# A change to a kernel

A Trainium2 kernel in raw Bass. Each change is traced through the code before it is run; then its result is given, and at the end why.

## The inputs

From the reference program:

~~~python
kernel_name = 'mk_adj_resnorm_d1_adj_r2_959adb'
_drawn_inputs = setup_inputs
def setup_inputs(seed: int=0):
    np.random.seed(seed)
    _w = jnp.asarray
    def _rec_inputs():
        import jax
        import jax.numpy as jnp
        _gk = jax.random.key(seed)
        x = -0.0002928 + 1 * jax.random.normal(jax.random.fold_in(_gk, 1), (8, 1024, 128), jnp.float32)
        _a = jax.random.bernoulli(jax.random.fold_in(_gk, 2), 0.015625, (8, 1024, 1024))
        adj = _a.astype(jnp.int32)
        return (x, adj)
    x, adj = _rec_inputs()
    def _L0_gnn_setup():
        import jax, jax.numpy as jnp
        import numpy as np
        LEAKY_SLOPE = 0.2
        NEG_INF = -9000000000000000.0
        def _edge_scores(h, a_k):
            e = jnp.einsum('bid,bjd->bij', h * a_k[:, 0], h)
            return jax.nn.leaky_relu(e, negative_slope=LEAKY_SLOPE)
        key = jax.random.key(seed)
        k1, k2, k3, k4, k5, k6 = jax.random.split(key, 6)
        B, N, D = (32, 256, 128)
        hidden = jax.random.normal(k1, (B, N, D), dtype=jnp.float32)
        adj = jax.random.randint(k2, (B, N, N), 0, 5, dtype=jnp.int32)
        a_0 = jax.random.normal(k3, (D, 1), dtype=jnp.float32)
        a_1 = jax.random.normal(k4, (D, 1), dtype=jnp.float32)
        a_2 = jax.random.normal(k5, (D, 1), dtype=jnp.float32)
        a_3 = jax.random.normal(k6, (D, 1), dtype=jnp.float32)
        return {'hidden': hidden, 'adj': adj, 'a_0': a_0, 'a_1': a_1, 'a_2': a_2, 'a_3': a_3}
    _L0_gnn_all = _L0_gnn_setup()
    _L0_gnn_in = {k: v for k, v in _L0_gnn_all.items() if k in ('a_0', 'a_1', 'a_2', 'a_3')}
    del _L0_gnn_all
    return {'x': x, 'adj': adj, 'L0_gnn_a_0': _L0_gnn_in['a_0'], 'L0_gnn_a_1': _L0_gnn_in['a_1'], 'L0_gnn_a_2': _L0_gnn_in['a_2'], 'L0_gnn_a_3': _L0_gnn_in['a_3']}
def setup_inputs(seed=0):
    import zlib
    import numpy as np
    out = dict(_drawn_inputs(seed))
    spreads = {}
    factors = {}
    for name, (base, spread) in spreads.items():
        noise = np.random.default_rng([zlib.crc32(name.encode()), seed]).standard_normal(out[name].shape)
        drawn = base * np.exp(spread * noise) if base else spread * noise
        out[name] = jnp.asarray(drawn.astype(out[name].dtype))
    for name, factor in factors.items():
        out[name] = (out[name] * factor).astype(out[name].dtype)
    return out
~~~

## The kernel

This version passes the check below.

~~~python
import concourse.bass as bass
from concourse import mybir
from contextlib import ExitStack
F32 = mybir.dt.float32
F16 = mybir.dt.float16
BF16 = mybir.dt.bfloat16
I32 = mybir.dt.int32
ALU = mybir.AluOpType
ACT = mybir.ActivationFunctionType
AX_X = mybir.AxisListType.X
AX_XY = mybir.AxisListType.XY
P = 128
SLOPE = 0.2
NEG_INF = -9000000000000000.0
EPS = 1e-05
BANK = 512
KINDS = 4
X_SCALE = 2.0 ** 9
AX_SCALE = 2.0 ** 6
A_LIMIT = 8.0
E_SCALE = X_SCALE * AX_SCALE
P_SCALE = 2.0 ** 10
NO_EDGE = 2.0 ** 70
MAX_LIMIT = 1e15
VAR_LIMIT = 1e30
WARM_UP = 7
WARM_GAP = 7
ADJ_SLOTS = 6
MASK_SLOTS = 6
X_SLOTS = 3
ROW_SLOTS = 3
Q = 4
Y_SLOTS = 3 * Q
PREP_FIRST = (0, 2)
PREP = (-1, 2)
PE_MASKED = 0
PLAIN = 3
def gnn_layer(nc, x, adj, a_all, out):
    B, N, D = x.shape
    T = N // P
    xd = x.rearrange("b (t p) d -> b p t d", p=P)
    adjd = adj.rearrange("b (t p) j -> b t p j", p=P)
    outd = out.rearrange("b (t p) d -> b t p d", p=P)
    ctx = ExitStack()
    with ctx:
        def sb(name, shape, dt=F32):
            return ctx.enter_context(nc.sbuf_tensor(name, shape, dt))
        def ps(name, shape, dt=F32):
            return ctx.enter_context(nc.psum_tensor(name, shape, dt))
        def sem(name):
            return ctx.enter_context(nc.semaphore(name))
        ident = sb("ident", [P, P])
        a_cols = sb("a_cols", [P, KINDS])
        g_x = sb("g_x", [P, T, D])
        g_hT = sb("g_hT", [P, N])
        g_ahT = sb("g_ahT", [P, KINDS, P])
        g_adj = sb("g_adj", [P, N], I32)
        g_is_kind = sb("g_is_kind", [P, KINDS, N], I32)
        g_sloped = sb("g_sloped", [P, N])
        g_leaky = sb("g_leaky", [P, N])
        g_scores = sb("g_scores", [P, N])
        g_probs = sb("g_probs", [P, N])
        g_probsT = sb("g_probsT", [P, T, P])
        g_small = sb("g_small", [P, 16])
        g_stats = sb("g_stats", [P, 6])
        g_y = sb("g_y", [P, D])
        g_o = sb("g_o", [P, D])
        ident_zeroed = sem("ident_zeroed")
        ident_ready = sem("ident_ready")
        a_loaded = sem("a_loaded")
        g_x_loaded = sem("g_x_loaded")
        g_adj_loaded = sem("g_adj_loaded")
        g_xT_ready = sem("g_xT_ready")
        g_hT_ready = sem("g_hT_ready")
        g_ahT_ready = sem("g_ahT_ready")
        g_dve_done = sem("g_dve_done")
        g_edges_ready = sem("g_edges_ready")
        g_sloped_ready = sem("g_sloped_ready")
        g_leaky_ready = sem("g_leaky_ready")
        g_selected = sem("g_selected")
        g_negmax_ready = sem("g_negmax_ready")
        g_probs_ready = sem("g_probs_ready")
        g_probsT_ready = sem("g_probsT_ready")
        g_probsT_copied = sem("g_probsT_copied")
        g_out_ready = sem("g_out_ready")
        g_var_ready = sem("g_var_ready")
        g_std_ready = sem("g_std_ready")
        g_o_ready = sem("g_o_ready")
        g_stored = sem("g_stored")
        g_negmax = g_small[:, 0:1]
        g_sum = g_small[:, 1:2]
        g_rsum = g_small[:, 2:3]
        g_meanvar = g_small[:, 3:5]
        g_vareps = g_small[:, 5:6]
        g_std = g_small[:, 6:7]
        g_rstd = g_small[:, 7:8]
        G = B * T
        QUADS = G // Q
        XW = 2 * D + 16
        x_raw = sb("x_raw", [P, X_SLOTS, T, D + 1])
        xs = sb("xs", [P, T, D])
        x_pair = sb("x_pair", [P, 2, T, XW], F16)
        a_0 = sb("a_0", [P, 1])
        a_factor = sb("a_factor", [P, 1])
        warm = sb("warm", [P, BANK], BF16)
        hT = sb("hT", [P, 2, 4, N], F16)
        adj_in = sb("adj_in", [P, ADJ_SLOTS, N], I32)
        mask = sb("mask", [P, MASK_SLOTS, N], BF16)
        ident_bf = sb("ident_bf", [P, P], BF16)
        sloped = sb("sloped", [P, 2, N])
        neg_scores = sb("neg_scores", [P, ROW_SLOTS, N])
        row_min = sb("row_min", [P, G])
        probs = sb("probs", [P, ROW_SLOTS, N])
        pT_hi = sb("pT_hi", [P, 2, N], F16)
        pT_lo = sb("pT_lo", [P, 2, N], F16)
        y = sb("y", [P, Y_SLOTS, D + 4])
        stats = sb("stats", [P, Y_SLOTS, 6])
        mean_var = sb("mean_var", [P, Y_SLOTS, 2])
        eps_part = sb("eps_part", [P, Y_SLOTS])
        std_inv = sb("std_inv", [P, Y_SLOTS])
        neg_mean = sb("neg_mean", [P, Y_SLOTS])
        shift = sb("shift", [P, Y_SLOTS])
        variance = sb("variance", [P, G])
        power = sb("power", [P, Q])
        y_out = sb("y_out", [P, 2, Q, D])
        ones = sb("ones", [P, 1])
        faults = sb("faults", [P, 3 * G + 2])
        fault_count = sb("fault_count", [P, 1])
        fault_flag = sb("fault_flag", [1, 1], I32)
        ps_edge = ps("ps_edge", [P, 2, N])
        ps_trans = ps("ps_trans", [P, T, P])
        ps_out = ps("ps_out", [P, BANK])
        ps_prep = ps("ps_prep", [P, BANK])
        ps_edges = ps_edge[:, 0, :]
        consts_ready = sem("consts_ready")
        ones_ready = sem("ones_ready")
        a_0_loaded = sem("a_0_loaded")
        factor_ready = sem("factor_ready")
        warm_ready = sem("warm_ready")
        first_loaded = [sem(f"first_loaded{k}") for k in range(2)]
        x_loaded = [sem(f"x_loaded{k}") for k in range(X_SLOTS)]
        adj_loaded = [sem(f"adj_loaded{k}") for k in range(ADJ_SLOTS)]
        xs_ready = sem("xs_ready")
        x_high_ready = sem("x_high_ready")
        x_split = sem("x_split")
        pair_landed = [sem(f"pair_landed{k}") for k in range(2)]
        prepT_ready = sem("prepT_ready")
        prep_high_ready = sem("prep_high_ready")
        prep_rest_ready = sem("prep_rest_ready")
        prep_scaled_ready = sem("prep_scaled_ready")
        hT_ready = sem("hT_ready")
        first_adj_loaded = [sem(f"first_adj_loaded{k}") for k in range(2)]
        first_high_ready = sem("first_high_ready")
        first_rest_ready = sem("first_rest_ready")
        first_tile_ready = sem("first_tile_ready")
        mask_ready = sem("mask_ready")
        edges_ready = sem("edges_ready")
        sloped_ready = sem("sloped_ready")
        masked_ready = sem("masked_ready")
        scores_ready = sem("scores_ready")
        probs_ready = sem("probs_ready")
        pT_ready = sem("pT_ready")
        hi_ready = sem("hi_ready")
        lo_ready = sem("lo_ready")
        last_pT_ready = sem("last_pT_ready")
        last_hi_ready = sem("last_hi_ready")
        last_lo_ready = sem("last_lo_ready")
        pv_ready = sem("pv_ready")
        y_ready = sem("y_ready")
        stats_ready = sem("stats_ready")
        moments_ready = sem("moments_ready")
        eps_ready = sem("eps_ready")
        variance_ready = sem("variance_ready")
        std_ready = sem("std_ready")
        neg_mean_ready = sem("neg_mean_ready")
        shift_ready = sem("shift_ready")
        last_out_ready = sem("last_out_ready")
        last_stored = [sem(f"last_stored{k}") for k in range(3)]
        out_ready = sem("out_ready")
        out_stored = [sem(f"out_stored{k}") for k in range(2)]
        faults_step = sem("faults_step")
        faults_ready = sem("faults_ready")
        faults_summed = sem("faults_summed")
        flag_ready = sem("flag_ready")
        block = ctx.enter_context(nc.Block())
        adjg = adj.rearrange("b (t p) j -> (b t) p j", p=P)
        outq = out.rearrange("b (q s p) d -> (b q) p s d", p=P, s=Q)
        def general_sync(sp):
            sp.sem_inc(g_stored, 16)
            with sp.Fori(0, B) as b:
                sp.wait_ge(g_o_ready, b * T + 1)
                sp.dma_start(g_x[:, :, :], xd[bass.ds(b, 1)].rearrange("a p t d -> (a p) t d")).then_inc(g_x_loaded, 16)
                with sp.Fori(0, T) as t:
                    sp.wait_ge(g_ahT_ready, b * T + t + 1)
                    sp.dma_start(g_adj[:, :], adjd[bass.ds(b, 1), bass.ds(t, 1)].rearrange("a c p j -> (a c p) j")).then_inc(g_adj_loaded, 16)
                    sp.wait_ge(g_o_ready, b * T + t + 2)
                    sp.dma_start(outd[bass.ds(b, 1), bass.ds(t, 1)].rearrange("a c p d -> (a c p) d"), g_o[:, :]).then_inc(g_stored, 16)
            sp.wait_ge(g_stored, 16 * B * T + 16)
        def general_tensor(pe):
            pe.sem_inc(g_probsT_ready, 1)
            with pe.Fori(0, B) as b:
                pe.wait_ge(g_x_loaded, b * 16 + 16)
                pe.wait_ge(g_probsT_copied, b * T + 1)
                for t in range(T):
                    last = pe.transpose(ps_trans[:, t, :], g_x[:, t, :], ident[:, :])
                last.then_inc(g_xT_ready, 1)
                pe.wait_ge(g_hT_ready, b + 1)
                pe.nop(nofuse=True)
                with pe.Fori(0, T) as t:
                    pe.wait_ge(g_ahT_ready, b * T + t + 2)
                    for k in range(KINDS):
                        pe.wait_ge(g_leaky_ready, (b * T + t) * KINDS + k + 1)
                        for c in range(0, N, BANK):
                            last = pe.matmul(ps_edges[:, c:c + BANK], g_ahT[:, k, :], g_hT[:, c:c + BANK],
                                             start=True, stop=True)
                        last.then_inc(g_edges_ready, 1)
                    pe.wait_ge(g_probs_ready, b * T + t + 1)
                    for j in range(T):
                        last = pe.transpose(ps_trans[:, j, :], g_probs[:, j * P:(j + 1) * P], ident[:, :])
                    last.then_inc(g_probsT_ready, 1)
                    pe.wait_ge(g_probsT_copied, b * T + t + 2)
                    for j in range(T):
                        last = pe.matmul(ps_out[:, 0:D], g_probsT[:, j, :], g_x[:, j, :],
                                         start=(j == 0), stop=(j == T - 1))
                    last.then_inc(g_out_ready, 1)
        def general_scalar(act):
            with act.Fori(0, B * T) as g:
                for k in range(KINDS):
                    act.wait_ge(g_edges_ready, g * KINDS + k + 1)
                    act.wait_ge(g_leaky_ready, g * KINDS + k + 1)
                    act.activation(g_sloped[:, :], ps_edges[:, :], ACT.Copy, scale=SLOPE).then_inc(g_sloped_ready, 1)
                act.wait_ge(g_negmax_ready, g + 1)
                act.wait_ge(g_probsT_ready, g + 1)
                act.activation(g_probs[:, :], g_scores[:, :], ACT.Exp, bias=g_negmax,
                               accum_out=g_sum).then_inc(g_probs_ready, 1)
                act.wait_ge(g_var_ready, g + 1)
                act.activation(g_std, g_vareps, ACT.Sqrt).then_inc(g_std_ready, 1)
        def general_vector(dve):
            for credited in (g_o_ready, g_ahT_ready, g_leaky_ready, g_probsT_copied):
                dve.sem_inc(credited, 1)
            with dve.Fori(0, B) as b:
                dve.wait_ge(g_xT_ready, b + 1)
                dve.tensor_copy(g_hT[:, :], ps_trans[:, :, :].rearrange("p t d -> p (t d)")).then_inc(g_hT_ready, 1)
                dve.wait_ge(g_hT_ready, b + 1)
                dve.nop(nofuse=True)
                with dve.Fori(0, T) as t:
                    g = b * T + t
                    STEPS = 5
                    dve.wait_ge(g_adj_loaded, g * 16 + 16)
                    dve.memset(g_scores[:, :], NEG_INF)
                    for k in range(KINDS):
                        dve.tensor_scalar(g_ahT[:, k, :], g_hT[:, bass.ds(t * P, P)], a_cols[:, k:k + 1], None, ALU.mult)
                        last = dve.tensor_scalar(g_is_kind[:, k, :], g_adj[:, :], float(k + 1), None, ALU.is_equal)
                    last.then_inc(g_ahT_ready, 1)
                    dve.wait_ge(g_ahT_ready, g + 2)
                    for k in range(KINDS):
                        dve.wait_ge(g_sloped_ready, g * KINDS + k + 1)
                        dve.tensor_tensor(g_leaky[:, :], ps_edges[:, :], g_sloped[:, :], ALU.max).then_inc(g_leaky_ready, 1)
                        dve.wait_ge(g_leaky_ready, g * KINDS + k + 2)
                        dve.nop(nofuse=True)
                        dve.copy_predicated(g_scores[:, :], g_is_kind[:, k, :], g_leaky[:, :]).then_inc(g_selected, 1)
                        dve.wait_ge(g_selected, g * KINDS + k + 1)
                    dve.tensor_reduce(g_negmax, g_scores[:, :], axis=AX_X, op=ALU.max, negate=True).then_inc(g_negmax_ready, 1)
                    dve.wait_ge(g_probsT_ready, g + 2)
                    dve.tensor_copy(g_probsT[:, :, :], ps_trans[:, :, :]).then_inc(g_probsT_copied, 1)
                    dve.reciprocal(g_rsum, g_sum).then_inc(g_dve_done, 1)
                    dve.wait_ge(g_out_ready, g + 1)
                    dve.wait_ge(g_dve_done, g * STEPS + 1)
                    dve.scalar_tensor_tensor(g_y[:, :], ps_out[:, 0:D], g_rsum,
                                             g_x[:, bass.ds(t, 1), :].rearrange("p a d -> p (a d)"),
                                             op0=ALU.mult, op1=ALU.add).then_inc(g_dve_done, 1)
                    dve.wait_ge(g_dve_done, g * STEPS + 2)
                    dve.bn_stats(g_stats[:, :], g_y[:, :]).then_inc(g_dve_done, 1)
                    dve.wait_ge(g_dve_done, g * STEPS + 3)
                    dve.nop(nofuse=True)
                    dve.bn_aggr(g_meanvar, g_stats[:, :]).then_inc(g_dve_done, 1)
                    dve.wait_ge(g_dve_done, g * STEPS + 4)
                    dve.tensor_scalar(g_vareps, g_meanvar[:, 1:2], EPS, None, ALU.add).then_inc(g_var_ready, 1)
                    dve.wait_ge(g_std_ready, g + 1)
                    dve.reciprocal(g_rstd, g_std).then_inc(g_dve_done, 1)
                    dve.wait_ge(g_dve_done, g * STEPS + 5)
                    dve.wait_ge(g_stored, g * 16 + 16)
                    dve.tensor_scalar(g_o[:, :], g_y[:, :], g_meanvar[:, 0:1], g_rstd,
                                      ALU.subtract, ALU.mult).then_inc(g_o_ready, 1)
        def wait_x(eng, b):
            if b == 0:
                for k in range(2):
                    eng.wait_ge(first_loaded[k], 16)
            else:
                eng.wait_ge(x_loaded[b % X_SLOTS], 16 * (b // X_SLOTS + (1 if b % X_SLOTS else 0)))
        def load_adj(sp, g):
            if g >= ADJ_SLOTS:
                sp.wait_ge(mask_ready, g - ADJ_SLOTS + 1)
            s = g % ADJ_SLOTS
            sp.dma_start(adj_in[:, s, :], adjg[g]).then_inc(adj_loaded[s], 16)
        def load_first_half(eng, k):
            h = slice(k * Q, (k + 1) * Q)
            eng.dma_start(x_raw[:, 0, h, 0:D], xd[0, :, h, :]).then_inc(first_loaded[k], 16)
        def load_first_adj(eng, k):
            c = slice(k * BANK, (k + 1) * BANK)
            eng.dma_start(adj_in[:, 0, c], adjg[0][:, c]).then_inc(first_adj_loaded[k], 16)
        def load_x(sp, b):
            if b >= X_SLOTS:
                sp.wait_ge(y_ready, (b - X_SLOTS + 1) * T)
            s = b % X_SLOTS
            sp.dma_start(x_raw[:, s, :, 0:D], xd[b]).then_inc(x_loaded[s], 16)
        def store_out(sp, i):
            sp.wait_ge(out_ready, i + 1)
            sp.dma_start(outq[i], y_out[:, i % 2, :, :]).then_inc(out_stored[i % 2], 16)
        def prep_place(h):
            if h == 1:
                return ps_trans[:, 0:Q, :].rearrange("p t d -> p (t d)")
            return ps_prep[:, :]
        def prepare_transposes(pe, h):
            b, k = h // 2, h % 2
            if b == 0:
                pe.wait_ge(first_loaded[k], 16)
            else:
                wait_x(pe, b)
            if h >= 2:
                pe.wait_ge(hT_ready, h)
            for s in range(Q):
                last = pe.transpose(prep_place(h)[:, s * P:(s + 1) * P], x_raw[:, b % X_SLOTS, Q * k + s, 0:D], ident[:, :])
            last.then_inc(prepT_ready, 1)
        def prep_step(h):
            b, k = h // 2, h % 2
            return T * (b - 1) + (PREP_FIRST[k] if b == 1 else PREP[k])
        def prepare_high(act, h):
            b, half = h // 2, slice(h % 2 * BANK, (h % 2 + 1) * BANK)
            act.wait_ge(prepT_ready, h + 1)
            act.activation(hT[:, b % 2, 0, half], ps_prep[:, :], ACT.Copy, scale=X_SCALE).then_inc(prep_high_ready, 1)
        def prepare_rest(dve, h):
            b, half = h // 2, slice(h % 2 * BANK, (h % 2 + 1) * BANK)
            dve.wait_ge(prep_high_ready, h - 1)
            dve.scalar_tensor_tensor(hT[:, b % 2, 1, half], ps_prep[:, :], X_SCALE, hT[:, b % 2, 0, half],
                                     op0=ALU.mult, op1=ALU.subtract).then_inc(prep_rest_ready, 1)
        def prepare_scaled(act, h):
            b, half = h // 2, slice(h % 2 * BANK, (h % 2 + 1) * BANK)
            act.wait_ge(prep_rest_ready, h - 1)
            act.activation(hT[:, b % 2, 2, half], ps_prep[:, :], ACT.Copy, scale=a_factor[:, 0:1]).then_inc(prep_scaled_ready, 1)
        def prepare_scaled_rest(dve, h):
            b, half = h // 2, slice(h % 2 * BANK, (h % 2 + 1) * BANK)
            dve.wait_ge(prep_scaled_ready, h - 1)
            dve.scalar_tensor_tensor(hT[:, b % 2, 3, half], ps_prep[:, :], a_factor[:, 0:1], hT[:, b % 2, 2, half],
                                     op0=ALU.mult, op1=ALU.subtract).then_inc(hT_ready, 1)
        def first_part(first, end):
            h = first // BANK
            return prep_place(h)[:, first - h * BANK:end - h * BANK]
        def first_high(act, kind, first, end):
            scale = X_SCALE if kind == 0 else a_factor[:, 0:1]
            return act.activation(hT[:, 0, kind, first:end], first_part(first, end), ACT.Copy, scale=scale)
        def first_rest(dve, kind, first, end):
            scale = X_SCALE if kind == 0 else a_factor[:, 0:1]
            return dve.scalar_tensor_tensor(hT[:, 0, kind + 1, first:end], first_part(first, end), scale,
                                            hT[:, 0, kind, first:end], op0=ALU.mult, op1=ALU.subtract)
        def scale_first_x(pool):
            wait_x(pool, 0)
            pool.tensor_scalar(xs[:, :, :], x_raw[:, 0, :, 0:D], X_SCALE, 1.0, ALU.mult, ALU.mult).then_inc(xs_ready, 1)
        def high_first_x(act):
            wait_x(act, 0)
            act.activation(x_pair[:, 0, :, D:2 * D], x_raw[:, 0, :, 0:D], ACT.Copy, scale=X_SCALE).then_inc(x_high_ready, 1)
        def rest_first_x(pool, k):
            half = slice(Q * k, Q * k + Q)
            pool.wait_ge(x_high_ready, 1)
            pool.wait_ge(xs_ready, 1)
            pool.tensor_tensor(x_pair[:, 0, half, 0:D], xs[:, half, :], x_pair[:, 0, half, D:2 * D],
                               ALU.subtract).then_inc(x_split, 1)
        def turn_x(sp, b):
            sp.wait_ge(hT_ready, 2 * b + 2)
            if b >= 2:
                sp.wait_ge(pv_ready, (b - 1) * T)
            for part in range(2):
                sp.dma_start_transpose(x_pair[:, b % 2, :, (1 - part) * D:(2 - part) * D],
                                       hT[:, b % 2, part, :]).then_inc(pair_landed[b % 2], 16)
        def make_first_mask(pool, k):
            c = slice(k * BANK, (k + 1) * BANK)
            pool.wait_ge(first_adj_loaded[k], 16)
            return pool.tensor_scalar(mask[:, 0, c], adj_in[:, 0, c], -1.0, NO_EDGE, ALU.add, ALU.mult)
        def make_mask(pool, g):
            pool.wait_ge(adj_loaded[g % ADJ_SLOTS], 16 * (g // ADJ_SLOTS + (1 if g % ADJ_SLOTS else 0)))
            if g in range(MASK_SLOTS, MASK_SLOTS + PLAIN):
                pool.wait_ge(edges_ready, g - MASK_SLOTS + 1)
            if g >= MASK_SLOTS + PLAIN:
                pool.wait_ge(masked_ready, g - MASK_SLOTS - PLAIN + 1)
            pool.tensor_scalar(mask[:, g % MASK_SLOTS, :], adj_in[:, g % ADJ_SLOTS, :], -1.0, NO_EDGE,
                               ALU.add, ALU.mult).then_inc(mask_ready, 1)
        def masked_on_pe(g):
            return N if g < PLAIN or g == G - 1 else PE_MASKED
        def add_mask(pool, g):
            c = masked_on_pe(g)
            pool.wait_ge(sloped_ready, g + 1)
            pool.wait_ge(mask_ready, g + 1)
            pool.tensor_tensor(sloped[:, g % 2, c:N], sloped[:, g % 2, c:N], mask[:, g % MASK_SLOTS, c:N],
                               ALU.add).then_inc(masked_ready, 1)
        def edges(pe, g):
            b, t = g // T, g % T
            z = ps_edge[:, g % 2, :]
            if g == 0:
                pe.wait_ge(first_tile_ready, 1)
            else:
                pe.wait_ge(hT_ready, 2 * b + 2)
            if g >= 2:
                pe.wait_ge(scores_ready, g - 1)
            rows = slice(t * P, (t + 1) * P)
            covered = masked_on_pe(g)
            def product(kind, m, start, stop):
                for c in range(0, N, BANK):
                    last = pe.matmul(z[:, c:c + BANK], hT[:, b % 2, kind, rows], hT[:, b % 2, m, c:c + BANK],
                                     start=start, stop=stop)
                return last
            def mask_part(stop):
                pe.wait_ge(mask_ready, g + 1)
                for c in range(0, covered, BANK):
                    end = min(c + BANK, covered)
                    last = pe.matmul(z[:, c:end], ident_bf[:, :], mask[:, g % MASK_SLOTS, c:end], start=False, stop=stop)
                return last
            product(2, 0, True, False)
            product(2, 1, False, False)
            if covered == N:
                product(3, 0, False, False)
                last = mask_part(True)
            else:
                last = product(3, 0, False, True)
            last.then_inc(edges_ready, 1)
        def slope(act, g):
            act.wait_ge(edges_ready, g + 1)
            act.activation(sloped[:, g % 2, :], ps_edge[:, g % 2, :], ACT.Relu,
                           scale=(1.0 - SLOPE) / SLOPE).then_inc(sloped_ready, 1)
        def merge(dve, g):
            if masked_on_pe(g) == N:
                dve.wait_ge(sloped_ready, g + 1)
            else:
                dve.wait_ge(masked_ready, g - PLAIN + 1)
            if g >= ROW_SLOTS:
                dve.wait_ge(probs_ready, g - ROW_SLOTS + 1)
            dve.tensor_tensor_reduce(out=neg_scores[:, g % ROW_SLOTS, :], in0=ps_edge[:, g % 2, :], in1=sloped[:, g % 2, :],
                                     scale=-1.0 / E_SCALE, scalar=3.0e38, op0=ALU.add, op1=ALU.min,
                                     accum_out=row_min[:, g:g + 1]).then_inc(scores_ready, 1)
        def exponentials(act, g):
            act.wait_ge(scores_ready, g + 1)
            if g >= ROW_SLOTS:
                act.wait_ge(pT_ready, 2 * (g - ROW_SLOTS) + 2)
            act.activation(probs[:, g % ROW_SLOTS, :], neg_scores[:, g % ROW_SLOTS, :], ACT.Exp, bias=row_min[:, g:g + 1],
                           scale=-1.0).then_inc(probs_ready, 1)
        def transposes(pe, g):
            pe.wait_ge(probs_ready, g + 1)
            if g == 0:
                pe.wait_ge(hT_ready, 2)
            for j in range(T):
                if g >= 1 and j % Q == 0:
                    pe.wait_ge(lo_ready, 2 * (g - 1) + j // Q + 1)
                last = pe.transpose(ps_trans[:, j, :], probs[:, g % ROW_SLOTS, j * P:(j + 1) * P], ident[:, :])
                if j % Q == Q - 1:
                    last.then_inc(pT_ready, 1)
        def split_high(act, g):
            if g >= 2:
                act.wait_ge(pv_ready, g - 1)
            for k in range(2):
                half = slice(k * BANK, (k + 1) * BANK)
                act.wait_ge(pT_ready, 2 * g + k + 1)
                act.activation(pT_hi[:, g % 2, half], ps_trans[:, k * Q:(k + 1) * Q, :].rearrange("p t d -> p (t d)"),
                               ACT.Copy, scale=P_SCALE).then_inc(hi_ready, 1)
        def split_rest(dve, g):
            for k in range(2):
                half = slice(k * BANK, (k + 1) * BANK)
                dve.wait_ge(hi_ready, 2 * g + k + 1)
                dve.scalar_tensor_tensor(pT_lo[:, g % 2, half],
                                         ps_trans[:, k * Q:(k + 1) * Q, :].rearrange("p t d -> p (t d)"), P_SCALE,
                                         pT_hi[:, g % 2, half], op0=ALU.mult, op1=ALU.subtract).then_inc(lo_ready, 1)
        def last_transposes(pe, g):
            pe.wait_ge(probs_ready, g + 1)
            pe.wait_ge(scores_ready, g + 1)
            for k in range(2):
                for j in range(k * Q, (k + 1) * Q):
                    last = pe.transpose(ps_edge[:, g % 2, j * P:(j + 1) * P], probs[:, g % ROW_SLOTS, j * P:(j + 1) * P],
                                        ident[:, :])
                last.then_inc(last_pT_ready, 1)
        def last_high(act, g, k):
            half = slice(k * BANK, (k + 1) * BANK)
            act.wait_ge(last_pT_ready, 2 * (g - G + 2) + k + 1)
            act.wait_ge(pv_ready, g - 1)
            act.activation(pT_hi[:, g % 2, half], ps_edge[:, g % 2, half], ACT.Copy, scale=P_SCALE).then_inc(last_hi_ready, 1)
        def last_rest(dve, g, k):
            half = slice(k * BANK, (k + 1) * BANK)
            dve.wait_ge(last_hi_ready, 2 * (g - G + 2) + k + 1)
            dve.scalar_tensor_tensor(pT_lo[:, g % 2, half], ps_edge[:, g % 2, half], P_SCALE, pT_hi[:, g % 2, half],
                                     op0=ALU.mult, op1=ALU.subtract).then_inc(last_lo_ready, 1)
        def gather_place(g):
            return ps_prep if g in (G - 3, G - 1) else ps_out
        def gather(pe, g):
            b = g // T
            if g % T == 0:
                if b == 0:
                    pe.wait_ge(x_split, 2)
                else:
                    pe.wait_ge(pair_landed[b % 2], 32 * ((b + 1) // 2))
            place = gather_place(g)
            if g < G - 2:
                pe.wait_ge(lo_ready, 2 * g + 2)
            if g >= G - 2:
                pe.wait_ge(y_ready, g - 1)
            elif g >= 1 and g != G - 3:
                pe.wait_ge(y_ready, g)
            for j in range(T):
                if g >= G - 2 and j % Q == 0:
                    pe.wait_ge(last_lo_ready, 2 * (g - G + 2) + j // Q + 1)
                pj = slice(j * P, (j + 1) * P)
                pe.matmul(place[:, 0:D + 1], pT_hi[:, g % 2, pj], x_pair[:, b % 2, j, D:2 * D + 1],
                          start=(j == 0), stop=False)
                pe.matmul(place[:, 0:D], pT_hi[:, g % 2, pj], x_pair[:, b % 2, j, 0:D], start=False, stop=False)
                last = pe.matmul(place[:, 0:D + 1], pT_lo[:, g % 2, pj], x_pair[:, b % 2, j, D:2 * D + 1],
                                 start=False, stop=(j == T - 1))
            last.then_inc(pv_ready, 1)
        def residual(dve, g):
            b, t = g // T, g % T
            if g >= Y_SLOTS:
                dve.wait_ge(out_ready, g // Q - 2)
            dve.wait_ge(pv_ready, g + 1)
            dve.scalar_tensor_tensor(y[:, g % Y_SLOTS, 0:D + 1], x_raw[:, b % X_SLOTS, t, :],
                                     gather_place(g)[:, D:D + 1], gather_place(g)[:, 0:D + 1], op0=ALU.mult, op1=ALU.add).then_inc(y_ready, 1)
        def statistics(dve, g):
            dve.wait_ge(y_ready, g + 1)
            dve.bn_stats(stats[:, g % Y_SLOTS, :], y[:, g % Y_SLOTS, 0:D]).then_inc(stats_ready, 1)
        def moments(dve, g):
            dve.wait_ge(stats_ready, g + 1)
            dve.bn_aggr(mean_var[:, g % Y_SLOTS, :], stats[:, g % Y_SLOTS, :]).then_inc(moments_ready, 1)
        def eps_parts(dve, g, count):
            rows = slice(g % Y_SLOTS, g % Y_SLOTS + count)
            dve.wait_ge(y_ready, g + count)
            dve.scalar_tensor_tensor(eps_part[:, rows], y[:, rows, D], EPS, y[:, rows, D],
                                     op0=ALU.mult, op1=ALU.mult).then_inc(eps_ready, 1)
        def variances(dve, n, g, count):
            rows = slice(g % Y_SLOTS, g % Y_SLOTS + count)
            dve.wait_ge(moments_ready, g + count)
            dve.wait_ge(eps_ready, n + 1)
            dve.tensor_tensor(variance[:, g:g + count], mean_var[:, rows, 1], eps_part[:, rows], ALU.add).then_inc(variance_ready, 1)
        def inverse_std(pool, n, g, count):
            rows = slice(g % Y_SLOTS, g % Y_SLOTS + count)
            pool.wait_ge(variance_ready, n + 1)
            pool.tensor_tensor(std_inv[:, rows], variance[:, g:g + count], power[:, 0:count], ALU.pow).then_inc(std_ready, 1)
        def shifts(pool, n, g, count):
            rows = slice(g % Y_SLOTS, g % Y_SLOTS + count)
            pool.tensor_scalar(neg_mean[:, rows], mean_var[:, rows, 0], -1.0, 1.0, ALU.mult, ALU.mult).then_inc(neg_mean_ready, 1)
            pool.wait_ge(std_ready, n + 1)
            pool.wait_ge(neg_mean_ready, n + 1)
            pool.tensor_tensor(shift[:, rows], neg_mean[:, rows], std_inv[:, rows], ALU.mult).then_inc(shift_ready, 1)
        def normalise(act, n, g):
            k = g // Q % 2
            act.wait_ge(shift_ready, n + 1)
            if g >= 2 * Q:
                act.wait_ge(out_stored[k], 16 * (g // (2 * Q)))
            r = g % Y_SLOTS
            return act.activation(y_out[:, k, g % Q, :], y[:, r, 0:D], ACT.Identity, bias=shift[:, r:r + 1],
                                  scale=std_inv[:, r:r + 1])
        def normalise_last(dve, n, g):
            k = g // Q % 2
            dve.wait_ge(std_ready, n + 1)
            dve.wait_ge(out_stored[k], 16 * (g // (2 * Q)))
            r = g % Y_SLOTS
            dve.tensor_scalar(y_out[:, k, g % Q, :], y[:, r, 0:D], mean_var[:, r, 0:1], std_inv[:, r:r + 1],
                              ALU.subtract, ALU.mult).then_inc(last_out_ready, 1)
        def needs_general(eng):
            eng.wait_ge(flag_ready, 1)
            return eng.value_load(fault_flag[0:1, 0:1]) != 0
        @block.sync
        def _(sp):
            sp.dma_start(a_0[:, :], a_all[0]).then_inc(a_0_loaded, 16)
            load_first_half(sp, 1)
            load_first_adj(sp, 1)
            for g in range(1, 4):
                load_adj(sp, g)
            load_x(sp, 1)
            for g in range(4, ADJ_SLOTS):
                load_adj(sp, g)
            load_x(sp, 2)
            for k in range(KINDS):
                sp.dma_start(a_cols[:, k:k + 1], a_all[k]).then_inc(a_loaded, 16)
            for g in range(ADJ_SLOTS, G):
                load_adj(sp, g)
                if g % T == 0 and g // T - 1 in range(1, B - 1):
                    turn_x(sp, g // T - 1)
                if g % T == 4 and g // T + 1 in range(X_SLOTS, B):
                    load_x(sp, g // T + 1)
                if g % Q == 3 and g >= 5 * Q:
                    store_out(sp, g // Q - 5)
            turn_x(sp, B - 1)
            for i in range(QUADS - 5, QUADS - 1):
                store_out(sp, i)
            sp.wait_ge(out_ready, QUADS)
            sp.dma_start(outq[QUADS - 1][:, 0:2, :], y_out[:, 1, 0:2, :]).then_inc(last_stored[0], 16)
            sp.wait_ge(last_out_ready, 2)
            sp.dma_start(outq[QUADS - 1][:, 3, :], y_out[:, 1, 3, :]).then_inc(last_stored[2], 16)
            sp.wait_ge(out_stored[0], 16 * QUADS // 2)
            sp.wait_ge(out_stored[1], 16 * (QUADS // 2 - 1))
            general_needed = needs_general(sp)
            for k in range(3):
                sp.wait_ge(last_stored[k], 16)
            with sp.If(general_needed):
                general_sync(sp)
        @block.gpsimd
        def _(pool):
            pool.memset(ident[:, :], 0.0).then_inc(ident_zeroed, 1)
            pool.memset(power[:, :], -0.5)
            pool.memset(ones[:, :], 1.0)
            pool.wait_ge(ident_zeroed, 1)
            pool.affine_select(out=ident[:, :], in_=ident[:, :], compare_op=ALU.not_equal, fill=1.0, base=0,
                               pattern=[[-1, P]], channel_multiplier=1).then_inc(ident_ready, 1)
            pool.wait_ge(ident_ready, 1)
            pool.tensor_copy(ident_bf[:, :], ident[:, :]).then_inc(consts_ready, 1)
            pool.memset(x_pair[:, :, :, 2 * D:2 * D + 2], X_SCALE)
            pool.memset(x_raw[:, :, :, D:D + 1], 0.0)
            pool.memset(faults[:, 3 * G + 1:3 * G + 2], float(G)).then_inc(ones_ready, 1)
            scale_first_x(pool)
            make_first_mask(pool, 0)
            make_first_mask(pool, 1).then_inc(mask_ready, 1)
            make_mask(pool, 1)
            make_mask(pool, 2)
            for k in range(2):
                rest_first_x(pool, k)
            make_mask(pool, 3)
            make_mask(pool, 4)
            for g in range(G):
                if g % Q == 2 and g >= Q:
                    inverse_std(pool, g // Q - 1, g - Q - 2, Q)
                if g % Q == 3 and g >= Q:
                    shifts(pool, g // Q - 1, g - Q - 3, Q)
                if g + 3 < G - 1:
                    add_mask(pool, g + 3)
                if g + 5 < G:
                    make_mask(pool, g + 5)
            inverse_std(pool, QUADS - 1, G - Q, 2)
            shifts(pool, QUADS - 1, G - Q, 2)
            inverse_std(pool, QUADS, G - 2, 1)
            inverse_std(pool, QUADS + 1, G - 1, 1)
        @block.tensor
        def _(pe):
            def keep_warm(count):
                for _ in range(count):
                    pe.matmul(ps_out[:, :], warm[:, 0:P], warm[:, :], start=True, stop=True)
            pe.wait_ge(warm_ready, 1)
            keep_warm(WARM_UP)
            pe.wait_ge(ident_ready, 1)
            for h in range(2):
                prepare_transposes(pe, h)
            keep_warm(WARM_GAP)
            pe.wait_ge(consts_ready, 1)
            edges(pe, 0)
            edges(pe, 1)
            edges(pe, 2)
            transposes(pe, 0)
            pe.wait_ge(ones_ready, 1)
            for g in range(G):
                for h in range(2, 2 * B):
                    if g == prep_step(h):
                        prepare_transposes(pe, h)
                if g + 3 < G:
                    edges(pe, g + 3)
                if g + 1 < G - 2:
                    transposes(pe, g + 1)
                elif g + 1 < G:
                    last_transposes(pe, g + 1)
                gather(pe, g)
            pe.wait_ge(faults_ready, 1)
            pe.matmul(ps_out[0:1, 0:1], fault_count[:, :], ones[:, :], start=True, stop=True).then_inc(faults_summed, 1)
            with pe.If(needs_general(pe)):
                general_tensor(pe)
        @block.scalar
        def _(act):
            load_first_half(act, 0)
            load_first_adj(act, 0)
            act.wait_ge(prepT_ready, 1)
            first_high(act, 0, 0, BANK)
            act.wait_ge(factor_ready, 1)
            first_high(act, 2, 0, P).then_inc(first_high_ready, 1)
            act.wait_ge(prepT_ready, 2)
            first_high(act, 0, BANK, N).then_inc(first_high_ready, 1)
            act.wait_ge(first_rest_ready, 1)
            first_high(act, 2, P, BANK).then_inc(first_high_ready, 1)
            act.wait_ge(first_tile_ready, 1)
            first_high(act, 2, BANK, N).then_inc(first_high_ready, 1)
            high_first_x(act)
            slope(act, 0)
            slope(act, 1)
            exponentials(act, 0)
            slope(act, 2)
            split_high(act, 0)
            exponentials(act, 1)
            for g in range(G):
                for h in range(2, 2 * B):
                    if g == prep_step(h):
                        prepare_high(act, h)
                    if g == prep_step(h) + 1:
                        prepare_scaled(act, h)
                if g + 3 < G:
                    slope(act, g + 3)
                if g + 1 < G - 2:
                    split_high(act, g + 1)
                elif g + 1 < G:
                    for k in range(2):
                        last_high(act, g + 1, k)
                if g + 2 < G - 1:
                    exponentials(act, g + 2)
                if g + 3 == G - 1:
                    exponentials(act, g + 3)
                if g >= Q + 3:
                    done = normalise(act, (g - 3) // Q - 1, g - Q - 3)
                    if g % Q == 2:
                        done.then_inc(out_ready, 1)
            for s in range(G - Q - 3, G - 2):
                done = normalise(act, s // Q, s)
                if s in (G - Q - 1, G - 3):
                    done.then_inc(out_ready, 1)
            act.wait_ge(last_out_ready, 1)
            act.dma_start(outq[QUADS - 1][:, 2, :], y_out[:, 1, 2, :]).then_inc(last_stored[1], 16)
            with act.If(needs_general(act)):
                general_scalar(act)
        @block.vector
        def _(dve):
            dve.memset(warm[:, :], 0.0).then_inc(warm_ready, 1)
            dve.wait_ge(a_0_loaded, 16)
            dve.tensor_scalar(a_factor[:, :], a_0[:, :], SLOPE * AX_SCALE, 1.0, ALU.mult, ALU.mult).then_inc(factor_ready, 1)
            dve.wait_ge(factor_ready, 1)
            dve.tensor_reduce(faults[:, 3 * G:3 * G + 1], a_0[:, :], axis=AX_X, op=ALU.max, apply_absolute_value=True)
            dve.wait_ge(first_high_ready, 1)
            first_rest(dve, 0, 0, BANK)
            first_rest(dve, 2, 0, P).then_inc(first_rest_ready, 1)
            dve.wait_ge(first_high_ready, 2)
            first_rest(dve, 0, BANK, N).then_inc(first_tile_ready, 1)
            dve.wait_ge(first_high_ready, 3)
            first_rest(dve, 2, P, BANK)
            dve.wait_ge(first_high_ready, 4)
            first_rest(dve, 2, BANK, N).then_inc(hT_ready, 2)
            merge(dve, 0)
            merge(dve, 1)
            for g in range(G):
                for h in range(2, 2 * B):
                    if g == prep_step(h) + 1:
                        prepare_rest(dve, h)
                    if g == prep_step(h) + 2:
                        prepare_scaled_rest(dve, h)
                if g < G - 2:
                    split_rest(dve, g)
                else:
                    for k in range(2):
                        last_rest(dve, g, k)
                if g in range(1, G - 1):
                    residual(dve, g - 1)
                if g >= 2:
                    moments(dve, g - 2)
                if g in range(1, G - 1):
                    statistics(dve, g - 1)
                if g % Q == 0 and g >= Q:
                    eps_parts(dve, g - Q, Q)
                if g % Q == 1 and g >= Q:
                    variances(dve, g // Q - 1, g - Q - 1, Q)
                if g + 2 < G - 1:
                    merge(dve, g + 2)
                if g + 3 == G - 1:
                    merge(dve, g + 3)
            eps_parts(dve, G - Q, 2)
            variances(dve, QUADS - 1, G - Q, 2)
            dve.tensor_scalar(faults[:, 3 * G:3 * G + 1], faults[:, 3 * G:3 * G + 1], A_LIMIT, None, ALU.is_ge)
            dve.tensor_scalar(faults[:, 0:G], row_min[:, :], MAX_LIMIT, None, ALU.is_ge)
            residual(dve, G - 2)
            statistics(dve, G - 2)
            eps_parts(dve, G - 2, 1)
            moments(dve, G - 2)
            variances(dve, QUADS, G - 2, 1)
            dve.tensor_scalar(faults[:, G:2 * G], row_min[:, :], -MAX_LIMIT, None, ALU.is_le)
            residual(dve, G - 1)
            statistics(dve, G - 1)
            eps_parts(dve, G - 1, 1)
            moments(dve, G - 1)
            variances(dve, QUADS + 1, G - 1, 1)
            normalise_last(dve, QUADS, G - 2)
            dve.wait_ge(variance_ready, QUADS + 2)
            dve.tensor_scalar(faults[:, 2 * G:3 * G], variance[:, :], VAR_LIMIT, -1.0, ALU.is_lt, ALU.mult).then_inc(faults_step, 1)
            normalise_last(dve, QUADS + 1, G - 1)
            dve.wait_ge(faults_step, 1)
            dve.tensor_reduce(fault_count[:, :], faults[:, :], axis=AX_X, op=ALU.add).then_inc(faults_ready, 1)
            dve.wait_ge(faults_summed, 1)
            dve.tensor_copy(fault_flag[:, :], ps_out[0:1, 0:1]).then_inc(flag_ready, 1)
            with dve.If(needs_general(dve)):
                dve.wait_ge(a_loaded, 16 * KINDS)
                general_vector(dve)
def kernel(x, adj, L0_gnn_a_0, L0_gnn_a_1, L0_gnn_a_2, L0_gnn_a_3):
    import numpy as np
    import concourse.bacc as bacc
    from concourse.bass_utils import run_bass_kernel_spmd
    given = {"x": x, "adj": adj, "a_0": L0_gnn_a_0, "a_1": L0_gnn_a_1, "a_2": L0_gnn_a_2, "a_3": L0_gnn_a_3}
    nc = bacc.Bacc("TRN2", target_bir_lowering=False, num_devices=1)
    arrays, aps = {}, {}
    for name, a in given.items():
        a = np.ascontiguousarray(a)
        arrays[f"in_{name}"] = a
        aps[name] = nc.dram_tensor(f"in_{name}", a.shape, mybir.dt.from_np(a.dtype), kind="ExternalInput").ap()
    out = nc.dram_tensor("out", arrays["in_x"].shape, mybir.dt.from_np(arrays["in_x"].dtype), kind="ExternalOutput").ap()
    gnn_layer(nc, aps["x"], aps["adj"], [aps[f"a_{k}"] for k in range(4)], out)
    r = run_bass_kernel_spmd(nc, [arrays], core_ids=[0])
    return r.results[0]["out"]
~~~

## The check

Each version is built for the chip and then run in the instruction-level simulator with its race detector on. The run must end, and the outputs must be finite and agree with the reference within bounds. A version can fail by a data race, a semaphore race, a deadlock, NaN or inf, wrong values, a read of memory that it has not written, or a refusal by the build. The simulator fills memory that was never written with NaN and refuses most reads of bytes that still belong to an earlier tile.

## Change 1, to the kernel above

~~~diff
--- before.py
+++ after.py
@@ -171,6 +171,7 @@
         moments_ready = sem("moments_ready")
         eps_ready = sem("eps_ready")
         variance_ready = sem("variance_ready")
+        last_variance_ready = sem("last_variance_ready")
         std_ready = sem("std_ready")
         neg_mean_ready = sem("neg_mean_ready")
         shift_ready = sem("shift_ready")
@@ -498,9 +499,9 @@
             if g < G - 2:
                 pe.wait_ge(lo_ready, 2 * g + 2)
             if g >= G - 2:
-                pe.wait_ge(y_ready, g - 1)
+                pe.wait_ge(eps_ready, g - 1)
             elif g >= 1 and g != G - 3:
-                pe.wait_ge(y_ready, g)
+                pe.wait_ge(eps_ready, g)
             for j in range(T):
                 if g >= G - 2 and j % Q == 0:
                     pe.wait_ge(last_lo_ready, 2 * (g - G + 2) + j // Q + 1)
@@ -524,19 +525,22 @@
         def moments(dve, g):
             dve.wait_ge(stats_ready, g + 1)
             dve.bn_aggr(mean_var[:, g % Y_SLOTS, :], stats[:, g % Y_SLOTS, :]).then_inc(moments_ready, 1)
-        def eps_parts(dve, g, count):
+        def eps_parts(dve, g):
+            r = g % Y_SLOTS
+            dve.wait_ge(y_ready, g + 1)
+            dve.scalar_tensor_tensor(eps_part[:, r:r + 1], y[:, r, D:D + 1], EPS, gather_place(g)[:, D:D + 1],
+                                     op0=ALU.mult, op1=ALU.mult).then_inc(eps_ready, 1)
+        def variances(eng, g, count, signal):
             rows = slice(g % Y_SLOTS, g % Y_SLOTS + count)
-            dve.wait_ge(y_ready, g + count)
-            dve.scalar_tensor_tensor(eps_part[:, rows], y[:, rows, D], EPS, y[:, rows, D],
-                                     op0=ALU.mult, op1=ALU.mult).then_inc(eps_ready, 1)
-        def variances(dve, n, g, count):
-            rows = slice(g % Y_SLOTS, g % Y_SLOTS + count)
-            dve.wait_ge(moments_ready, g + count)
-            dve.wait_ge(eps_ready, n + 1)
-            dve.tensor_tensor(variance[:, g:g + count], mean_var[:, rows, 1], eps_part[:, rows], ALU.add).then_inc(variance_ready, 1)
+            eng.wait_ge(moments_ready, g + count)
+            eng.wait_ge(eps_ready, g + count)
+            eng.tensor_tensor(variance[:, g:g + count], mean_var[:, rows, 1], eps_part[:, rows], ALU.add).then_inc(signal, 1)
         def inverse_std(pool, n, g, count):
             rows = slice(g % Y_SLOTS, g % Y_SLOTS + count)
-            pool.wait_ge(variance_ready, n + 1)
+            if n < QUADS - 1:
+                pool.wait_ge(variance_ready, n + 1)
+            else:
+                pool.wait_ge(last_variance_ready, n - QUADS + 2)
             pool.tensor_tensor(std_inv[:, rows], variance[:, g:g + count], power[:, 0:count], ALU.pow).then_inc(std_ready, 1)
         def shifts(pool, n, g, count):
             rows = slice(g % Y_SLOTS, g % Y_SLOTS + count)
@@ -621,6 +625,7 @@
             make_mask(pool, 4)
             for g in range(G):
                 if g % Q == 2 and g >= Q:
+                    variances(pool, g - Q - 2, Q, variance_ready)
                     inverse_std(pool, g // Q - 1, g - Q - 2, Q)
                 if g % Q == 3 and g >= Q:
                     shifts(pool, g // Q - 1, g - Q - 3, Q)
@@ -748,32 +753,28 @@
                 if g >= 2:
                     moments(dve, g - 2)
                 if g in range(1, G - 1):
+                    eps_parts(dve, g - 1)
                     statistics(dve, g - 1)
-                if g % Q == 0 and g >= Q:
-                    eps_parts(dve, g - Q, Q)
-                if g % Q == 1 and g >= Q:
-                    variances(dve, g // Q - 1, g - Q - 1, Q)
                 if g + 2 < G - 1:
                     merge(dve, g + 2)
                 if g + 3 == G - 1:
                     merge(dve, g + 3)
-            eps_parts(dve, G - Q, 2)
-            variances(dve, QUADS - 1, G - Q, 2)
+            variances(dve, G - Q, 2, last_variance_ready)
             dve.tensor_scalar(faults[:, 3 * G:3 * G + 1], faults[:, 3 * G:3 * G + 1], A_LIMIT, None, ALU.is_ge)
             dve.tensor_scalar(faults[:, 0:G], row_min[:, :], MAX_LIMIT, None, ALU.is_ge)
             residual(dve, G - 2)
+            eps_parts(dve, G - 2)
             statistics(dve, G - 2)
-            eps_parts(dve, G - 2, 1)
             moments(dve, G - 2)
-            variances(dve, QUADS, G - 2, 1)
+            variances(dve, G - 2, 1, last_variance_ready)
             dve.tensor_scalar(faults[:, G:2 * G], row_min[:, :], -MAX_LIMIT, None, ALU.is_le)
             residual(dve, G - 1)
             statistics(dve, G - 1)
-            eps_parts(dve, G - 1, 1)
+            eps_parts(dve, G - 1)
             moments(dve, G - 1)
-            variances(dve, QUADS + 1, G - 1, 1)
+            variances(dve, G - 1, 1, last_variance_ready)
             normalise_last(dve, QUADS, G - 2)
-            dve.wait_ge(variance_ready, QUADS + 2)
+            dve.wait_ge(last_variance_ready, 3)
             dve.tensor_scalar(faults[:, 2 * G:3 * G], variance[:, :], VAR_LIMIT, -1.0, ALU.is_lt, ALU.mult).then_inc(faults_step, 1)
             normalise_last(dve, QUADS + 1, G - 1)
             dve.wait_ge(faults_step, 1)
~~~

### Trace

1. The diff in order, with B=8, T=8, G=64, Q=4, QUADS=16, Y_SLOTS=12.
 - New semaphore `last_variance_ready`.
 - `gather` on PE waits on `eps_ready` instead of `y_ready`, with the same numbers.
 - `eps_parts` handles one row and takes its second factor from `gather_place(g)[:, D:D + 1]` (PSUM). `variances` takes an engine and a signal.
 - `inverse_std` chooses `variance_ready` for n<15, else `last_variance_ready`.
 - The Pool loop gains `variances(pool, g - Q - 2, Q, variance_ready)`.
 - The DVE loop gains `eps_parts(dve, g - 1)` and loses the quad calls. The DVE tail is rewired, and its fault check waits on `last_variance_ready` at 3.

2. New names: is `last_variance_ready` declared before use, and does every call match the new signatures? `sem("last_variance_ready")` sits in the list. The calls are `eps_parts(dve, g - 1)`, two tail `eps_parts`, one Pool `variances` and three DVE `variances`, all with the new arguments. One more semaphore on a list of fewer than 100 stays under the 256 on the core that the Trainium skill's overview gives, of which some are reserved. No memory grows.

3. Operands of the new `eps_parts`: in0 is `y[:, r, D:D + 1]` in SBUF, in1 is one fp32 PSUM column, and the output is `eps_part[:, r:r + 1]`; all are [128,1]. The PSUM page of the Trainium skill allows VectorE at most one tensor input from PSUM; there is exactly one. Value: `residual` computes x_raw column D times the sum plus the sum. Column D of `x_raw` is set by `pool.memset(x_raw[:, :, :, D:D + 1], 0.0)`, and x loads write only 0:D. So y[D] equals place[D], and the product is the former sum²·EPS.

4. Operands on Pool: `mean_var[:, rows, 1]`, `eps_part[:, rows]` and `variance[:, g:g + count]` all lie in SBUF as fp32, shape [128,4], so the ban on PSUM for GpSimd is not touched. Row slices start at 0, 4 or 8 and never cross 12.

5. Does PE overwrite a PSUM bank while `eps_parts` still reads it?
 - gather(1) waits `eps_ready` ≥ 1, which is eps_parts(0). A middle trip, gather(30), waits ≥ 30, covering rows 0..29.
 - gather(61) uses `ps_prep` and has no such wait. Its last preparation users were h=15, at prep_step 50, and the `hT_ready`/`lo_ready` chain of the following tiles covers that; the diff does not alter it.
 - gather(62) returns to `ps_out`, last read for row 60. It waits `eps_ready` ≥ 61, covering rows 0..60.
 - gather(63) returns to `ps_prep`, last read for row 61. It waits ≥ 62, covering rows 0..61.
 - `residual` also reads the bank. Since `eps_parts` itself runs `dve.wait_ge(y_ready, g + 1)` first, an `eps_ready` increment implies that the residual read has ended. All pairs are ordered.

6. The final PE matmul into `ps_out[0:1, 0:1]`: is eps_parts(62)'s read of `ps_out` ended? PE waits `faults_ready`. Before that increment DVE passes `variances(dve, G - 2, 1, ...)`, which waits `eps_ready` ≥ 63. That wait closes it.

7. Can the later release of the bank make a cycle? DVE trip g runs split_rest(g), residual(g-1), moments(g-2), eps_parts(g-1), statistics(g-1), merge(g+2). gather(g) already needed split_rest(g) and residual(g-1) from that trip. What now stands between residual and release is moments(g-2), whose `stats_ready` ≥ g-1 comes from the previous trip, and eps_parts itself, which needs only y. Neither needs gather(g). On gather(63), `eps_ready` 62 comes from trip 62, before last_rest(63) in trip 63. There is no cycle on this side.

8. Pool waits: at g=6, `variances(pool, 0, 4, ...)` waits `moments_ready` ≥ 4 and `eps_ready` ≥ 4. moments(3) is in DVE trip 5, eps_parts(3) in trip 4. Does DVE trip 5 need something Pool has not yet issued? Merges through merge(6), in trip 4, need add_mask(6), issued in Pool trip 3. The former wait was on a variance made later in that same trip 5, so the new one is no stricter. At g=62, rows 56..59: moments(59) in trip 61, eps(59) in trip 60; merge(62) in trip 60 needs add_mask(62), Pool trip 59. Both are reachable. From g=14 on, residual(12) in DVE trip 13 waits `out_ready` ≥ 1, fed by quad 0's shifts of Pool trip 7. No cycle appears.

9. Counts: Pool produces `variance_ready` 15 times (g=6,10,…,62) and its n runs 0..14, so n+1 matches. `last_variance_ready` is raised by DVE for rows 60–61, 62 and 63; n=15,16,17 wait 1,2,3. Each semaphore has one incrementing engine, so no wait can be met by a mixture. The first DVE tail call needs `moments_ready` ≥ 62 and `eps_ready` ≥ 62: the loop's last moments is row 61 in trip 63, its last eps row 61 in trip 62. Exact.

10. Pool's own write then read: Pool order does not hold back its cores, as the GPSIMD page warns. `inverse_std` still waits `variance_ready` ≥ n+1 between the write of `variance` and the pow.

11. Slot reuse: eps_parts(12) overwrites `eps_part` slot 0, and moments(12) overwrites `mean_var` slot 0, both now read by Pool. residual(12) waited `out_ready` ≥ 1. That follows ACT's quad-0 normalise, which waits `shift_ready`, which follows `std_ready`, which follows `variance_ready`: Pool's read has ended. For g=63, `out_ready` ≥ 13 covers quad 12, rows 48..51, including slot 3.

12. The moved producer of `variance`: DVE's fault check reads all 64 columns, but now waits only on `last_variance_ready` ≥ 3, DVE's own columns 60..63. Who orders columns 0..59, written by Pool? The instruction in front is `normalise_last(dve, QUADS, G - 2)`, which waits `std_ready` ≥ 17. That needs Pool's pow for n=0..16, and pows 0..14 each follow a wait on `variance_ready`. So all 15 Pool writes have completed before the check is issued. The suspicion closes on that wait.

13. The last `shifts(QUADS - 1, G - Q, 2)` reads means of rows 60–61; Pool's preceding wait `last_variance_ready` ≥ 1 follows DVE's `moments_ready` ≥ 62. normalise_last for 63 waits `std_ready` ≥ 18, raised by n=17. Both hold.

14. Weighing: no fault remains. The riskiest new access is DVE's read of `variance[:, :]` with Pool as writer, closed by `dve.wait_ge(std_ready, n + 1)` in `normalise_last`. Next is the late PSUM read in `eps_parts`, closed by `pe.wait_ge(eps_ready, g - 1)` and `pe.wait_ge(eps_ready, g)`. The forecast is a pass.

Verdict before the run: it passes the check (chance of passing: 93 in 100).

### Result

The version passed the check. It also gave the right result on a Trainium2 chip.

## Why change 1 passed

A near version failed with a semaphore race:

~~~text
SemaphoreRace: DVE (I-5948) increments semaphore 170:variance_ready from 15 to 16 and is not ordered after Pool (I-835)'s wait for it >= 15, which can be met by Pool (I-833) (incremented it to 15) and also by this update: on hardware the wait may pass after either.
~~~

From that version to this one:

~~~diff
--- before.py
+++ after.py
@@ -172,4 +172,5 @@
         eps_ready = sem("eps_ready")
         variance_ready = sem("variance_ready")
+        last_variance_ready = sem("last_variance_ready")
         std_ready = sem("std_ready")
         neg_mean_ready = sem("neg_mean_ready")
@@ -530,12 +531,15 @@
             dve.scalar_tensor_tensor(eps_part[:, r:r + 1], y[:, r, D:D + 1], EPS, gather_place(g)[:, D:D + 1],
                                      op0=ALU.mult, op1=ALU.mult).then_inc(eps_ready, 1)
-        def variances(eng, g, count):
+        def variances(eng, g, count, signal):
             rows = slice(g % Y_SLOTS, g % Y_SLOTS + count)
             eng.wait_ge(moments_ready, g + count)
             eng.wait_ge(eps_ready, g + count)
-            eng.tensor_tensor(variance[:, g:g + count], mean_var[:, rows, 1], eps_part[:, rows], ALU.add).then_inc(variance_ready, 1)
+            eng.tensor_tensor(variance[:, g:g + count], mean_var[:, rows, 1], eps_part[:, rows], ALU.add).then_inc(signal, 1)
         def inverse_std(pool, n, g, count):
             rows = slice(g % Y_SLOTS, g % Y_SLOTS + count)
-            pool.wait_ge(variance_ready, n + 1)
+            if n < QUADS - 1:
+                pool.wait_ge(variance_ready, n + 1)
+            else:
+                pool.wait_ge(last_variance_ready, n - QUADS + 2)
             pool.tensor_tensor(std_inv[:, rows], variance[:, g:g + count], power[:, 0:count], ALU.pow).then_inc(std_ready, 1)
         def shifts(pool, n, g, count):
@@ -622,5 +626,5 @@
             for g in range(G):
                 if g % Q == 2 and g >= Q:
-                    variances(pool, g - Q - 2, Q)
+                    variances(pool, g - Q - 2, Q, variance_ready)
                     inverse_std(pool, g // Q - 1, g - Q - 2, Q)
                 if g % Q == 3 and g >= Q:
@@ -756,5 +760,5 @@
                 if g + 3 == G - 1:
                     merge(dve, g + 3)
-            variances(dve, G - Q, 2)
+            variances(dve, G - Q, 2, last_variance_ready)
             dve.tensor_scalar(faults[:, 3 * G:3 * G + 1], faults[:, 3 * G:3 * G + 1], A_LIMIT, None, ALU.is_ge)
             dve.tensor_scalar(faults[:, 0:G], row_min[:, :], MAX_LIMIT, None, ALU.is_ge)
@@ -763,5 +767,5 @@
             statistics(dve, G - 2)
             moments(dve, G - 2)
-            variances(dve, G - 2, 1)
+            variances(dve, G - 2, 1, last_variance_ready)
             dve.tensor_scalar(faults[:, G:2 * G], row_min[:, :], -MAX_LIMIT, None, ALU.is_le)
             residual(dve, G - 1)
@@ -769,7 +773,7 @@
             eps_parts(dve, G - 1)
             moments(dve, G - 1)
-            variances(dve, G - 1, 1)
+            variances(dve, G - 1, 1, last_variance_ready)
             normalise_last(dve, QUADS, G - 2)
-            dve.wait_ge(variance_ready, QUADS + 2)
+            dve.wait_ge(last_variance_ready, 3)
             dve.tensor_scalar(faults[:, 2 * G:3 * G], variance[:, :], VAR_LIMIT, -1.0, ALU.is_lt, ALU.mult).then_inc(faults_step, 1)
             normalise_last(dve, QUADS + 1, G - 1)
~~~

Before the change DVE alone incremented `variance_ready`. Now Pool makes the first 15 quads' variances and DVE the last three groups, so the completion count is the likeliest place to break.

Pool's 15th `variances` (g=62, rows 56–59) is followed by `inverse_std` with n=14, waiting for 15. DVE's `variances(dve, G - Q, 2, ...)` waits only for `moments_ready` and `eps_ready` at 62, both from DVE itself. Nothing orders it after Pool's 15th increment or Pool's wait.

In the near version both raised `variance_ready`. The message names it: DVE I-5948 takes it from 15 to 16, unordered after Pool I-835's wait for 15, which Pool I-833's update or DVE's could satisfy. Pool might then compute its pow before its own sum has landed.

Here the `signal` argument sends DVE's updates to `last_variance_ready`, and `if n < QUADS - 1` splits the waits: Pool raises one to 15, DVE the other to 3. The rule is that a wait must not be open to an increment that it did not count and that is ordered neither after the wait nor after the increments that it counted; the message reports a breach of it.

DVE's fault check no longer waits for Pool's columns by name. `normalise_last(dve, QUADS, G - 2)` waits `std_ready` at 17, behind all 15 Pool waits on `variance_ready`.

The trace in hindsight. Step 9 decided it: 15 increments on `variance_ready` from Pool only, 3 on `last_variance_ready` from DVE only, with matching waits, so "no wait can be met by a mixture". That is exactly what the near version's message turns on. Step 12 closes the other consequence, the fault check's read of Pool's columns, through `std_ready` at 17. Step 10 rightly keeps a wait between Pool's write and its pow. The simulator pass settles the cycle doubts of steps 7 and 8 and the PSUM reuse of step 5 for that check; on the chip, the result was right in the run made.

To carry over. When part of a producer moves to another engine, check whether both engines now raise one semaphore without an order between them, and follow every later reader of the shared buffer to a wait that covers each producer's part.
